# Attention stage re-laid out: score rows by batch, head-blocked V with full-depth contraction, and a three-bank rotation for the front end

A Trainium2 kernel in raw Bass, reviewed for correctness before it was run.

## The reference

~~~python
import numpy as np
import jax
import jax.numpy as jnp
def _softmax(x, axis=-1):
    return jax.nn.softmax(x, axis=axis)
def _gelu(x):
    return jax.nn.gelu(x, approximate=True)
def _silu(x):
    return jax.nn.silu(x)
def _sigmoid(x):
    return jax.nn.sigmoid(x)
def _layernorm(x, axis=-1, eps=1e-5):
    m = jnp.mean(x, axis=axis, keepdims=True)
    v = jnp.var(x, axis=axis, keepdims=True)
    return (x - m) / jnp.sqrt(v + eps)
def _scatter_add(tgt, idx, src, axis=0):
    return tgt.at[idx].add(src)
def _segment_sum(src, seg, n):
    return jax.ops.segment_sum(src, seg, n)
kernel_name = 'mk_rec_standalone_d1_rec_acb1f1'
def setup_inputs(seed: int = 0):
    np.random.seed(seed)
    _w = jnp.asarray
    def _rec_inputs():
        import jax
        import jax.numpy as jnp
        _rk = jax.random.key(seed)
        r_input_emb = -7.10856e-05 + 0.999911 * jax.random.normal(jax.random.fold_in(_rk, 1), (16384, 64, 64), jnp.float32)
        return r_input_emb
    r_input_emb = _rec_inputs()
    def _L0_rec_setup():
        import jax, jax.numpy as jnp
        import numpy as np
        EPS = 1e-08
        def _split_heads(x, H):
            B, F, E = x.shape
            return x.reshape(B, F, H, E // H).transpose(2, 0, 1, 3)
        key = jax.random.key(seed)
        ks = jax.random.split(key, 6)
        B, F, E = (16384, 64, 64)
        s = 1.0 / np.sqrt(E)
        return {'input_emb': jax.random.normal(ks[0], (B, F, E), jnp.float32), 'QW': jax.random.normal(ks[1], (E, E), jnp.float32) * s, 'Qb': jnp.zeros((E,), jnp.float32), 'KW': jax.random.normal(ks[2], (E, E), jnp.float32) * s, 'Kb': jnp.zeros((E,), jnp.float32), 'VW': jax.random.normal(ks[3], (E, E), jnp.float32) * s, 'Vb': jnp.zeros((E,), jnp.float32), 'RW': jax.random.normal(ks[4], (E, E), jnp.float32) * s, 'Rb': jnp.zeros((E,), jnp.float32), 'gamma': jnp.ones((E,), jnp.float32), 'beta': jnp.zeros((E,), jnp.float32), 'num_head': 2}
    _L0_rec_all = _L0_rec_setup()
    _L0_rec_in = {k: v for k, v in _L0_rec_all.items() if k in ('QW', 'Qb', 'KW', 'Kb', 'VW', 'Vb', 'RW', 'Rb', 'gamma', 'beta', )}
    del _L0_rec_all
    return {
        "r_input_emb": r_input_emb,
        "L0_rec_QW": _L0_rec_in["QW"],
        "L0_rec_Qb": _L0_rec_in["Qb"],
        "L0_rec_KW": _L0_rec_in["KW"],
        "L0_rec_Kb": _L0_rec_in["Kb"],
        "L0_rec_VW": _L0_rec_in["VW"],
        "L0_rec_Vb": _L0_rec_in["Vb"],
        "L0_rec_RW": _L0_rec_in["RW"],
        "L0_rec_Rb": _L0_rec_in["Rb"],
        "L0_rec_gamma": _L0_rec_in["gamma"],
        "L0_rec_beta": _L0_rec_in["beta"],
    }
def reference(r_input_emb, L0_rec_QW, L0_rec_Qb, L0_rec_KW, L0_rec_Kb, L0_rec_VW, L0_rec_Vb, L0_rec_RW, L0_rec_Rb, L0_rec_gamma, L0_rec_beta):
    import jax
    import jax.numpy as jnp
    def _L0_rec_ref(input_emb, QW, Qb, KW, Kb, VW, Vb, RW, Rb, gamma, beta, num_head):
        import jax, jax.numpy as jnp
        import numpy as np
        EPS = 1e-08
        def _split_heads(x, H):
            B, F, E = x.shape
            return x.reshape(B, F, H, E // H).transpose(2, 0, 1, 3)
        relu = jax.nn.relu
        H = num_head
        B, F, E = input_emb.shape
        dh = E // H
        Q = _split_heads(relu(input_emb @ QW + Qb), H)
        K = _split_heads(relu(input_emb @ KW + Kb), H)
        V = _split_heads(relu(input_emb @ VW + Vb), H)
        w = jnp.einsum('hbqd,hbkd->hbqk', Q, K) / jnp.sqrt(jnp.float32(dh))
        w = jax.nn.softmax(w, axis=-1)
        out = jnp.einsum('hbqk,hbkd->hbqd', w, V)
        out = out.transpose(1, 2, 0, 3).reshape(B, F, E)
        out = out + relu(input_emb @ RW + Rb)
        out = relu(out)
        mean = jnp.mean(out, axis=-1, keepdims=True)
        var = jnp.mean((out - mean) ** 2, axis=-1, keepdims=True)
        normed = (out - mean) / jnp.sqrt(var + EPS)
        return gamma * normed + beta
    y = _L0_rec_ref(r_input_emb, L0_rec_QW, L0_rec_Qb, L0_rec_KW, L0_rec_Kb, L0_rec_VW, L0_rec_Vb, L0_rec_RW, L0_rec_Rb, L0_rec_gamma, L0_rec_beta, 2)
    return y
_drawn_inputs = setup_inputs
def setup_inputs(seed=0):
    import zlib
    import numpy as np
    out = dict(_drawn_inputs(seed))
    spreads = {'L0_rec_Qb': (0.0, 0.8),
     'L0_rec_Kb': (0.0, 0.8),
     'L0_rec_Vb': (0.0, 0.1),
     'L0_rec_Rb': (0.0, 0.1),
     'L0_rec_gamma': (1.0, 0.2),
     'L0_rec_beta': (0.0, 0.1)}
    factors = {}
    for name, (base, spread) in spreads.items():
        noise = np.random.default_rng([zlib.crc32(name.encode()), seed]).standard_normal(out[name].shape)
        drawn = base * np.exp(spread * noise) if base else spread * noise
        out[name] = jnp.asarray(drawn.astype(out[name].dtype))
    for name, factor in factors.items():
        out[name] = (out[name] * factor).astype(out[name].dtype)
    return out
~~~

## The kernel before

This version passed the check below.

~~~python
from contextlib import ExitStack
import concourse.bass as bass
from concourse import mybir
ALU = mybir.AluOpType
ACT = mybir.ActivationFunctionType
AX_X = mybir.AxisListType.X
F32 = mybir.dt.float32
F32R = mybir.dt.float32r
P = 128
F = 64
E = 64
H = 2
DH = E // H
G = 2
NB = 8
COLS = NB * F
CHUNK = NB * P
PARTS = 2
U = 2
NU = NB // U
VR = 2 * E
VW = DH + 1
EPS = 1e-08
UNROLL = 4
def rec_attention(nc, x, qw, qb, kw, kb, vw, vb, rw, rb, gamma, beta, out):
    n_batch, _, _ = x.shape
    n_chunks = n_batch * F // CHUNK
    assert n_chunks * CHUNK == n_batch * F and n_chunks % UNROLL == 0 and n_chunks >= 2 * UNROLL
    scale = float(DH) ** -0.5
    x_view = x.rearrange("b f e -> (b f) e").rearrange("(c n p) e -> c p n e", n=NB, p=P)
    out_view = out.rearrange("b f e -> (b f) e").rearrange("(c n p) e -> c p n e", n=NB, p=P)
    with ExitStack() as ctx:
        def sb(name, shape, dt=F32):
            return ctx.enter_context(nc.sbuf_tensor(name, shape, dt))
        def bank(name):
            return ctx.enter_context(nc.psum_tensor(name, [P, 512], F32))
        def sem(name):
            return ctx.enter_context(nc.semaphore(name))
        ident = sb("ident", [P, P])
        ident_r = sb("ident_r", [P, P], F32R)
        wqk = sb("wqk", [P, G, P])
        wqk_high = sb("wqk_high", [P, G, P], F32R)
        wqk_low = sb("wqk_low", [P, G, P], F32R)
        qk_bias = sb("qk_bias", [P, G])
        wvr = sb("wvr", [P, VR])
        vr_bias = sb("vr_bias", [P, VR])
        eps_all = sb("eps_all", [P, NB])
        minus_half = sb("minus_half", [P, NB])
        gamma_all = sb("gamma_all", [P, E])
        beta_all = sb("beta_all", [P, E])
        x_in = [sb(f"x_in{i}", [P, NB, E]) for i in range(2)]
        x_parts = [sb(f"x_parts{i}", [P, NB, PARTS, E], F32R) for i in range(2)]
        xt = sb("xt", [P, NB, P], F32R)
        q_t = [sb(f"q_t{i}", [P, NB, H, F]) for i in range(2)]
        k_t = [sb(f"k_t{i}", [P, NB, G, F]) for i in range(2)]
        vr_raw = [sb(f"vr_raw{i}", [P, NB, VR]) for i in range(2)]
        v = [sb(f"v{i}", [P, NB, H, VW]) for i in range(2)]
        row_max = [sb(f"row_max{u}", [P, NU * G]) for u in range(U)]
        shifted = [sb(f"shifted{u}", [P, NU * G, F]) for u in range(U)]
        probs = [sb(f"probs{u}", [P, NU, P]) for u in range(U)]
        probs_t = [sb(f"probs_t{u}", [P, NU, H, F]) for u in range(U)]
        recip = [sb(f"recip{u}", [P, NU, H]) for u in range(U)]
        attn = [sb(f"attn{u}", [P, NU, E]) for u in range(U)]
        y = [sb(f"y{i}", [P, NB, E]) for i in range(2)]
        stats = sb("stats", [P, NB, 6])
        moments = [sb(f"moments{i}", [P, NB, 2]) for i in range(2)]
        var_eps = sb("var_eps", [P, NB])
        rstd = sb("rstd", [P, NB])
        centred = sb("centred", [P, NB, E])
        normed = sb("normed", [P, NB, E])
        scaled = sb("scaled", [P, NB, E])
        y_out = [sb(f"y_out{i}", [P, NB, E]) for i in range(2)]
        front = [bank(f"front{i}") for i in range(2)]
        score = [bank(f"score{u}") for u in range(U)]
        turned = [bank(f"turned{u}") for u in range(U)]
        attn_ps = [bank(f"attn_ps{u}") for u in range(U)]
        const_zeroed = sem("const_zeroed")
        const_loaded = sem("const_loaded")
        const_made = sem("const_made")
        x_loaded = [sem(f"x_loaded{i}") for i in range(2)]
        x_high_made = sem("x_high_made")
        x_low_made = sem("x_low_made")
        xt_ready = sem("xt_ready")
        xt_copied = sem("xt_copied")
        qk_ready = sem("qk_ready")
        qk_copied = sem("qk_copied")
        vr_ready = sem("vr_ready")
        vr_biased = sem("vr_biased")
        v_copied = sem("v_copied")
        scores_ready = sem("scores_ready")
        max_found = sem("max_found")
        shift_done = sem("shift_done")
        exp_done = sem("exp_done")
        probs_turned = sem("probs_turned")
        probs_t_copied = sem("probs_t_copied")
        attn_ready = sem("attn_ready")
        recip_done = sem("recip_done")
        attn_normed = sem("attn_normed")
        y_added = sem("y_added")
        stats_done = sem("stats_done")
        moments_done = sem("moments_done")
        var_eps_done = sem("var_eps_done")
        rstd_done = sem("rstd_done")
        y_free = sem("y_free")
        normed_done = sem("normed_done")
        scaled_done = sem("scaled_done")
        result_done = sem("result_done")
        stored = [sem(f"stored{i}") for i in range(2)]
        N_CONST_DMAS = 8 * 2 + 2 + 2 * 2
        block = ctx.enter_context(nc.Block())
        @block.sync
        def _(sp):
            for part in range(PARTS):
                r = slice(part * E, (part + 1) * E)
                q_column, k_column = part, 1 - part
                for dst, src in (
                    (wqk[r, 0, 0:E], qw), (wqk[r, 0, E:P], kw), (wqk[r, 1, 0:E], kw), (wqk[r, 1, E:P], qw),
                    (wvr[r, 0:E], vw), (wvr[r, E:VR], rw),
                    (qk_bias[r, q_column:q_column + 1], qb.rearrange("(e o) -> e o", o=1)),
                    (qk_bias[r, k_column:k_column + 1], kb.rearrange("(e o) -> e o", o=1)),
                    (vr_bias[r, 0:E], vb.partition_broadcast(E)),
                    (vr_bias[r, E:VR], rb.partition_broadcast(E)),
                ):
                    sp.dma_start(dst, src).then_inc(const_loaded, 16)
            sp.dma_start(gamma_all[:, :], gamma.partition_broadcast(P)).then_inc(const_loaded, 16)
            sp.dma_start(beta_all[:, :], beta.partition_broadcast(P)).then_inc(const_loaded, 16)
            def load(c, slot):
                sp.dma_start(x_in[slot][:, :, :], x_view[c]).then_inc(x_loaded[slot], 16)
            def store(c, slot):
                sp.wait_ge(result_done, c + 1)
                sp.dma_start(out_view[c], y_out[slot][:, :, :]).then_inc(stored[slot], 16)
            load(0, 0)
            load(1, 1)
            for c in range(2, 6):
                sp.wait_ge(x_low_made, c - 1)
                load(c, c % 2)
            store(0, 0)
            with sp.Fori(0, n_chunks // 2 - 3) as pair:
                for k in range(1, 3):
                    sp.wait_ge(x_low_made, 2 * pair + k + 4)
                    load(2 * pair + k + 5, 1 - k % 2)
                    store(2 * pair + k, k % 2)
            for c in range(n_chunks - 5, n_chunks):
                store(c, c % 2)
            for k in range(2):
                sp.wait_ge(stored[k], 16 * (n_chunks // 2))
        @block.gpsimd
        def _(pool):
            for m in (ident, *q_t, *k_t):
                last = nc.gpsimd.memset(m[:], 0.0)
            last.then_inc(const_zeroed, 1)
            pool.wait_ge(const_zeroed, 1)
            nc.gpsimd.affine_select(out=ident[:, :], in_=ident[:, :], compare_op=ALU.not_equal, fill=1.0, base=0,
                                    pattern=[[-1, P]], channel_multiplier=1).then_inc(const_zeroed, 1)
            nc.gpsimd.memset(eps_all[:, :], EPS)
            nc.gpsimd.memset(minus_half[:, :], -0.5).then_inc(y_free, 1)
            for i in range(2):
                last = nc.gpsimd.memset(v[i][:], 1.0)
            last.then_inc(const_made, 1)
            pool.wait_ge(const_loaded, 16 * N_CONST_DMAS)
            def finish(c, slot):
                whole = [P, NB, E]
                mean = moments[slot][:, :, 0:1].to_broadcast(whole)
                pool.wait_ge(moments_done, c + 1)
                pool.tensor_tensor(var_eps[:, :].unsqueeze(2), moments[slot][:, :, 1:2],
                                   eps_all[:, :].unsqueeze(2), ALU.add).then_inc(var_eps_done, 1)
                pool.wait_ge(var_eps_done, c + 1)
                pool.tensor_tensor(rstd[:, :], var_eps[:, :], minus_half[:, :], ALU.pow).then_inc(rstd_done, 1)
                pool.tensor_tensor(centred[:, :, :], y[slot][:, :, :], mean, ALU.subtract).then_inc(y_free, 1)
                pool.wait_ge(y_free, c + 2)
                pool.wait_ge(rstd_done, c + 1)
                pool.tensor_tensor(normed[:, :, :], centred[:, :, :],
                                   rstd[:, :].unsqueeze(2).to_broadcast(whole),
                                   ALU.mult).then_inc(normed_done, 1)
                pool.wait_ge(normed_done, c + 1)
                pool.tensor_tensor(scaled[:, :, :], normed[:, :, :],
                                   gamma_all[:, :].unsqueeze(1).to_broadcast(whole),
                                   ALU.mult).then_inc(scaled_done, 1)
                pool.wait_ge(scaled_done, c + 1)
            def add_beta(c, slot):
                pool.tensor_tensor(y_out[slot][:, :, :], scaled[:, :, :],
                                   beta_all[:, :].unsqueeze(1).to_broadcast([P, NB, E]),
                                   ALU.add).then_inc(result_done, 1)
            for c in range(2):
                finish(c, c)
                add_beta(c, c)
            with pool.Fori(1, n_chunks // 2) as pair:
                for k in range(2):
                    finish(2 * pair + k, k)
                    pool.wait_ge(stored[k], 16 * pair)
                    add_beta(2 * pair + k, k)
        @block.scalar
        def _(act):
            act.wait_ge(const_made, 1)
            act.wait_ge(const_loaded, 16 * N_CONST_DMAS)
            def split_high(c, slot, loads, fresh):
                act.wait_ge(x_loaded[slot], loads)
                if not fresh:
                    act.wait_ge(xt_ready, 2 * (c - 1))
                nc.scalar.activation(x_parts[slot][:, :, 0, :], x_in[slot][:, :, :],
                                     ACT.Copy).then_inc(x_high_made, 1)
            def copy_xt(c):
                for u in range(U):
                    act.wait_ge(xt_ready, 2 * c + u + 1)
                    nc.scalar.activation(xt[:, u * NU:(u + 1) * NU, :].rearrange("k n p -> k (n p)"),
                                         front[u][:, :].bitcast(F32R), ACT.Copy).then_inc(xt_copied, 1)
            def relu_q(c, g, par):
                act.wait_ge(qk_ready, 2 * c + g + 1)
                for h in range(H):
                    r = slice(g * E + h * DH, g * E + (h + 1) * DH)
                    nc.scalar.activation(q_t[par][r, :, h, :], front[g][r, :].rearrange("k (n q) -> k n q", n=NB),
                                         ACT.Relu, bias=qk_bias[r, g:g + 1])
            def relu_k(c, g, par):
                r = slice((1 - g) * E, (2 - g) * E)
                nc.scalar.activation(k_t[par][g * E:(g + 1) * E, :, g, :],
                                     front[g][r, :].rearrange("k (n q) -> k n q", n=NB), ACT.Relu,
                                     bias=qk_bias[r, g:g + 1]).then_inc(qk_copied, 1)
            def relu_v(c, u, par, fresh):
                act.wait_ge(vr_biased, 2 * c + u + 1)
                if not fresh:
                    act.wait_ge(attn_ready, 2 * (c - 2) + u + 1)
                nc.scalar.activation(
                    v[par][:, u * NU:(u + 1) * NU, :, 0:DH],
                    vr_raw[par][:, u * NU:(u + 1) * NU, 0:E].rearrange("p n (h d) -> p n h d", h=H),
                    ACT.Relu).then_inc(v_copied, 1)
            def exps(c, u):
                act.wait_ge(shift_done, 2 * c + u + 1)
                nc.scalar.activation(probs[u][:, :, :].rearrange("p n (g k) -> p (n g) k", g=G), shifted[u][:, :, :],
                                     ACT.Exp, scale=scale).then_inc(exp_done, 1)
            def copy_probs_t(c, u):
                act.wait_ge(probs_turned, 2 * c + u + 1)
                nc.scalar.activation(probs_t[u][:, :, :, :].rearrange("p n h q -> p (n h q)"), turned[u][:, :],
                                     ACT.Copy).then_inc(probs_t_copied, 1)
            def step(c, par, kind):
                last, early = kind == "last", kind == "early"
                if kind not in ("next_to_last", "last"):
                    split_high(c + 2, par, 8 * (c - par) + 32, False)
                if not last:
                    copy_xt(c + 1)
                exps(c, 0)
                if not last:
                    relu_q(c + 1, 0, 1 - par)
                    relu_k(c + 1, 0, 1 - par)
                    relu_q(c + 1, 1, 1 - par)
                exps(c, 1)
                if not last:
                    relu_k(c + 1, 1, 1 - par)
                copy_probs_t(c, 0)
                relu_v(c, 0, par, early)
                copy_probs_t(c, 1)
                relu_v(c, 1, par, early)
            for c in range(2):
                split_high(c, c, 16, True)
            copy_xt(0)
            for g in range(G):
                relu_q(0, g, 0)
                relu_k(0, g, 0)
            step(0, 0, "early")
            step(1, 1, "early")
            with act.Fori(0, n_chunks // UNROLL - 1) as i:
                for k in range(2, 2 + UNROLL):
                    step(UNROLL * i + k, k % 2, "middle")
            step(n_chunks - 2, 0, "next_to_last")
            step(n_chunks - 1, 1, "last")
        @block.vector
        def _(dve):
            dve.wait_ge(const_loaded, 16 * N_CONST_DMAS)
            dve.wait_ge(const_made, 1)
            nc.vector.tensor_copy(ident_r[:, :], ident[:, :])
            nc.vector.tensor_copy(wqk_high[:, :, :], wqk[:, :, :]).then_inc(const_made, 1)
            dve.wait_ge(const_made, 2)
            nc.vector.tensor_tensor(wqk_low[:, :, :], wqk[:, :, :], wqk_high[:, :, :].bitcast(F32),
                                    ALU.subtract).then_inc(const_made, 1)
            def split_low(c, slot):
                dve.wait_ge(x_high_made, c + 1)
                nc.vector.tensor_tensor(x_parts[slot][:, :, 1, :], x_in[slot][:, :, :],
                                        x_parts[slot][:, :, 0, :].bitcast(F32),
                                        ALU.subtract).then_inc(x_low_made, 1)
            def shift(c, u):
                n = 2 * c + u + 1
                rows = score[u][:, :].rearrange("p (n k) -> p n k", n=NU * G)
                dve.wait_ge(scores_ready, n)
                nc.vector.tensor_reduce(row_max[u][:, :], rows, AX_X, ALU.max).then_inc(max_found, 1)
                dve.wait_ge(max_found, n)
                nc.vector.tensor_tensor(shifted[u][:, :, :], rows,
                                        row_max[u][:, :].unsqueeze(2).to_broadcast([P, NU * G, F]),
                                        ALU.subtract).then_inc(shift_done, 1)
            def bias_vr(c, u, par, fresh):
                dve.wait_ge(vr_ready, 2 * c + u + 1)
                if not fresh:
                    dve.wait_ge(y_added, 2 * (c - 2) + u + 1)
                nc.vector.tensor_tensor(
                    vr_raw[par][:, u * NU:(u + 1) * NU, :], front[u][:, :].rearrange("p (n e) -> p n e", n=NU),
                    vr_bias[:, :].unsqueeze(1).to_broadcast([P, NU, VR]), ALU.add).then_inc(vr_biased, 1)
            def combine(c, u, par):
                n = 2 * c + u + 1
                acc = attn_ps[u][:, 0:NU * H * VW].rearrange("p (n d) -> p n d", n=NU * H)
                dve.wait_ge(attn_ready, n)
                nc.vector.reciprocal(recip[u][:, :, :].rearrange("p n h -> p (n h)").unsqueeze(2),
                                     acc[:, :, DH:VW]).then_inc(recip_done, 1)
                dve.wait_ge(recip_done, n)
                nc.vector.tensor_tensor(
                    attn[u][:, :, :].rearrange("p n (h d) -> p (n h) d", h=H), acc[:, :, 0:DH],
                    recip[u][:, :, :].rearrange("p n h -> p (n h)").unsqueeze(2).to_broadcast([P, NU * H, DH]),
                    ALU.mult).then_inc(attn_normed, 1)
                dve.wait_ge(attn_normed, n)
                nc.vector.scalar_tensor_tensor(
                    out=y[par][:, u * NU:(u + 1) * NU, :], in0=vr_raw[par][:, u * NU:(u + 1) * NU, E:VR], scalar=0.0,
                    in1=attn[u][:, :, :], op0=ALU.max, op1=ALU.add).then_inc(y_added, 1)
            def moments_of(c, u, par):
                dve.wait_ge(y_added, 2 * c + u + 1)
                for n in range(u * NU, (u + 1) * NU):
                    last = nc.vector.bn_stats(stats[:, n, :], y[par][:, n, :])
                last.then_inc(stats_done, 1)
            def finish_moments(c, par):
                dve.wait_ge(stats_done, 2 * c + 2)
                dve.nop(nofuse=True)
                for n in range(NB):
                    last = nc.vector.bn_aggr(moments[par][:, n, :], stats[:, n, :])
                last.then_inc(moments_done, 1)
            def step(c, par, kind):
                shift(c, 0)
                if kind not in ("first", "second"):
                    finish_moments(c - 2, par)
                    if kind != "third":
                        dve.wait_ge(y_free, c - 1)
                if kind != "first":
                    combine(c - 1, 0, 1 - par)
                if kind not in ("next_to_last", "last"):
                    split_low(c + 2, par)
                shift(c, 1)
                if kind != "first":
                    moments_of(c - 1, 0, 1 - par)
                    combine(c - 1, 1, 1 - par)
                if kind != "last":
                    bias_vr(c + 1, 0, 1 - par, kind == "first")
                if kind != "first":
                    moments_of(c - 1, 1, 1 - par)
                if kind != "last":
                    bias_vr(c + 1, 1, 1 - par, kind == "first")
            for c in range(2):
                split_low(c, c)
            for u in range(U):
                bias_vr(0, u, 0, True)
            step(0, 0, "first")
            step(1, 1, "second")
            with dve.Fori(0, n_chunks // UNROLL - 1) as i:
                for k in range(2, 2 + UNROLL):
                    step(UNROLL * i + k, k % 2, "middle")
            step(n_chunks - 2, 0, "next_to_last")
            step(n_chunks - 1, 1, "last")
            finish_moments(n_chunks - 2, 0)
            dve.wait_ge(y_free, n_chunks - 1)
            for u in range(U):
                combine(n_chunks - 1, u, 1)
                moments_of(n_chunks - 1, u, 1)
            finish_moments(n_chunks - 1, 1)
        @block.tensor
        def _(pe):
            pe.wait_ge(const_loaded, 16 * N_CONST_DMAS)
            pe.wait_ge(const_made, 3)
            def turn_x(c, par, fresh):
                pe.wait_ge(x_low_made, c + 1)
                for u in range(U):
                    if not fresh:
                        pe.wait_ge(vr_biased, 2 * (c - 1) + u + 1)
                    for n in range(NU):
                        last = nc.tensor.transpose(front[u][:, n * P:(n + 1) * P].bitcast(F32R),
                                                   x_parts[par][:, u * NU + n, :, :].rearrange("p a e -> p (a e)"),
                                                   ident_r[:, :])
                    last.then_inc(xt_ready, 1)
            def project_qk(c):
                pe.wait_ge(xt_copied, 2 * c + 2)
                for g in range(G):
                    tokens = xt[:, :, g * F:(g + 1) * F]
                    nc.tensor.matmul(front[g][:, :], wqk_high[:, g, :], tokens, start=True, stop=False)
                    nc.tensor.matmul(front[g][:, :], wqk_low[:, g, :], tokens, start=False,
                                     stop=True).then_inc(qk_ready, 1)
            def project_vr(c, u):
                pe.wait_ge(qk_copied, 2 * c + u + 1)
                for n in range(NU):
                    last = nc.tensor.matmul(front[u][:, n * VR:(n + 1) * VR], xt[:, u * NU + n, :].bitcast(F32),
                                            wvr[:, :], start=True, stop=True)
                last.then_inc(vr_ready, 1)
            def scores(c, u, par, first):
                if not first:
                    pe.wait_ge(shift_done, 2 * (c - 1) + u + 1)
                for n in range(NU):
                    last = nc.tensor.matmul(score[u][:, n * P:(n + 1) * P],
                                            q_t[par][:, u * NU + n, :, :].rearrange("k h q -> k (h q)"),
                                            k_t[par][:, u * NU + n, :, :].rearrange("k g q -> k (g q)"),
                                            start=True, stop=True)
                last.then_inc(scores_ready, 1)
            def turn_probs(c, u, first):
                pe.wait_ge(exp_done, 2 * c + u + 1)
                if not first:
                    pe.wait_ge(probs_t_copied, 2 * (c - 1) + u + 1)
                for n in range(NU):
                    last = nc.tensor.transpose(turned[u][:, n * P:(n + 1) * P], probs[u][:, n, :], ident[:, :])
                last.then_inc(probs_turned, 1)
            def attend(c, u, par, early):
                pe.wait_ge(probs_t_copied, 2 * c + u + 1)
                pe.wait_ge(v_copied, 2 * c + u + 1)
                if not early:
                    pe.wait_ge(attn_normed, 2 * (c - 1) + u + 1)
                pe.nop(nofuse=True)
                for n in range(NU):
                    for h in range(H):
                        for g in range(G):
                            r = slice(g * F, (g + 1) * F)
                            col = (n * H + h) * VW
                            last = nc.tensor.matmul(attn_ps[u][r, col:col + VW], probs_t[u][r, n, h, :],
                                                    v[par][r, u * NU + n, h, :], start=True, stop=True)
                last.then_inc(attn_ready, 1)
            def step(c, par, kind):
                first, last, early = kind == "first", kind == "last", kind == "second"
                nxt = 1 - par
                pe.wait_ge(qk_copied, 2 * c + 2)
                scores(c, 0, par, first)
                if not last:
                    turn_x(c + 1, nxt, False)
                if not first:
                    attend(c - 1, 0, nxt, early)
                if not last:
                    project_qk(c + 1)
                scores(c, 1, par, first)
                turn_probs(c, 0, first)
                if not first:
                    attend(c - 1, 1, nxt, early)
                if not last:
                    project_vr(c + 1, 0)
                turn_probs(c, 1, first)
                if not last:
                    project_vr(c + 1, 1)
            turn_x(0, 0, True)
            project_qk(0)
            project_vr(0, 0)
            project_vr(0, 1)
            step(0, 0, "first")
            step(1, 1, "second")
            with pe.Fori(0, n_chunks // UNROLL - 1) as i:
                for k in range(2, 2 + UNROLL):
                    step(UNROLL * i + k, k % 2, "middle")
            step(n_chunks - 2, 0, "middle")
            step(n_chunks - 1, 1, "last")
            for u in range(U):
                attend(n_chunks - 1, u, 1, False)
_INS = ["r_input_emb", "L0_rec_QW", "L0_rec_Qb", "L0_rec_KW", "L0_rec_Kb", "L0_rec_VW", "L0_rec_Vb", "L0_rec_RW",
        "L0_rec_Rb", "L0_rec_gamma", "L0_rec_beta"]
def kernel(**inputs):
    import numpy as _np
    import concourse.bacc as _bacc
    from concourse import mybir as _mybir
    from concourse.bass_utils import run_bass_kernel_spmd as _run
    nc = _bacc.Bacc("TRN2", target_bir_lowering=False, num_devices=1)
    arrays, args = {}, []
    for name in _INS:
        a = _np.ascontiguousarray(inputs[name])
        arrays[f"in_{name}_dram"] = a
        args.append(nc.dram_tensor(f"in_{name}_dram", a.shape, _mybir.dt.from_np(a.dtype), kind="ExternalInput").ap())
    out = nc.dram_tensor("out_0_dram", arrays["in_r_input_emb_dram"].shape, _mybir.dt.float32, kind="ExternalOutput").ap()
    rec_attention(nc, *args, out)
    r = _run(nc, [arrays], core_ids=[0])
    return r.results[0]["out_0_dram"]
~~~

## The change

The change swaps the block-diagonal operand of the score product, so that score rows are (batch, query) and columns are (head, key). After the transpose, both heads' keys then fill all 128 contraction rows. V is stored per batch as a block-diagonal matrix over heads with its ones column, which turns four small matmuls per tile into two with K=128 and N=66. One shared bank for transposed probabilities frees a PSUM bank, so the transposes, Q/K projections and V/R projections can rotate over three front banks and overlap more.

~~~diff
--- before.py
+++ after.py
@@ -50,16 +50,16 @@
         beta_all = sb("beta_all", [P, E])
         x_in = [sb(f"x_in{i}", [P, NB, E]) for i in range(2)]
         x_parts = [sb(f"x_parts{i}", [P, NB, PARTS, E], F32R) for i in range(2)]
         xt = sb("xt", [P, NB, P], F32R)
-        q_t = [sb(f"q_t{i}", [P, NB, H, F]) for i in range(2)]
-        k_t = [sb(f"k_t{i}", [P, NB, G, F]) for i in range(2)]
+        q_t = [sb(f"q_t{i}", [P, NB, G, F]) for i in range(2)]
+        k_t = [sb(f"k_t{i}", [P, NB, H, F]) for i in range(2)]
         vr_raw = [sb(f"vr_raw{i}", [P, NB, VR]) for i in range(2)]
-        v = [sb(f"v{i}", [P, NB, H, VW]) for i in range(2)]
-        row_max = [sb(f"row_max{u}", [P, NU * G]) for u in range(U)]
-        shifted = [sb(f"shifted{u}", [P, NU * G, F]) for u in range(U)]
+        v = [sb(f"v{i}", [P, NB, G, H, VW]) for i in range(2)]
+        row_max = [sb(f"row_max{u}", [P, NU * H]) for u in range(U)]
+        shifted = [sb(f"shifted{u}", [P, NU * H, F]) for u in range(U)]
         probs = [sb(f"probs{u}", [P, NU, P]) for u in range(U)]
-        probs_t = [sb(f"probs_t{u}", [P, NU, H, F]) for u in range(U)]
+        probs_t = [sb(f"probs_t{u}", [P, NU, G, F]) for u in range(U)]
         recip = [sb(f"recip{u}", [P, NU, H]) for u in range(U)]
         attn = [sb(f"attn{u}", [P, NU, E]) for u in range(U)]
         y = [sb(f"y{i}", [P, NB, E]) for i in range(2)]
         stats = sb("stats", [P, NB, 6])
@@ -69,11 +69,12 @@
         centred = sb("centred", [P, NB, E])
         normed = sb("normed", [P, NB, E])
         scaled = sb("scaled", [P, NB, E])
         y_out = [sb(f"y_out{i}", [P, NB, E]) for i in range(2)]
-        front = [bank(f"front{i}") for i in range(2)]
+        front = [bank(f"front{i}") for i in range(3)]
+        x_bank, qk_bank, vr_bank = (front[0], front[1]), (front[2], front[0]), (front[1], front[2])
         score = [bank(f"score{u}") for u in range(U)]
-        turned = [bank(f"turned{u}") for u in range(U)]
+        turned = bank("turned")
         attn_ps = [bank(f"attn_ps{u}") for u in range(U)]
         const_zeroed = sem("const_zeroed")
         const_loaded = sem("const_loaded")
         const_made = sem("const_made")
@@ -145,19 +146,23 @@
             for k in range(2):
                 sp.wait_ge(stored[k], 16 * (n_chunks // 2))
         @block.gpsimd
         def _(pool):
-            for m in (ident, *q_t, *k_t):
+            for m in (ident, *q_t, *k_t, *v):
                 last = nc.gpsimd.memset(m[:], 0.0)
             last.then_inc(const_zeroed, 1)
             pool.wait_ge(const_zeroed, 1)
             nc.gpsimd.affine_select(out=ident[:, :], in_=ident[:, :], compare_op=ALU.not_equal, fill=1.0, base=0,
                                     pattern=[[-1, P]], channel_multiplier=1).then_inc(const_zeroed, 1)
             nc.gpsimd.memset(eps_all[:, :], EPS)
             nc.gpsimd.memset(minus_half[:, :], -0.5).then_inc(y_free, 1)
-            for i in range(2):
-                last = nc.gpsimd.memset(v[i][:], 1.0)
-            last.then_inc(const_made, 1)
+            pool.wait_ge(y_free, 1)
+            for h in range(H):
+                for i in range(2):
+                    last = nc.gpsimd.memset(v[i][h * F:(h + 1) * F, :, :, h, DH:VW], 1.0)
+                last.then_inc(const_zeroed, 1)
+                pool.wait_ge(const_zeroed, 3 + h)
+            nc.gpsimd.nop(nofuse=True).then_inc(const_made, 1)
             pool.wait_ge(const_loaded, 16 * N_CONST_DMAS)
             def finish(c, slot):
                 whole = [P, NB, E]
                 mean = moments[slot][:, :, 0:1].to_broadcast(whole)
@@ -202,35 +207,37 @@
             def copy_xt(c):
                 for u in range(U):
                     act.wait_ge(xt_ready, 2 * c + u + 1)
                     nc.scalar.activation(xt[:, u * NU:(u + 1) * NU, :].rearrange("k n p -> k (n p)"),
-                                         front[u][:, :].bitcast(F32R), ACT.Copy).then_inc(xt_copied, 1)
+                                         x_bank[u][:, :].bitcast(F32R), ACT.Copy).then_inc(xt_copied, 1)
             def relu_q(c, g, par):
                 act.wait_ge(qk_ready, 2 * c + g + 1)
+                r = slice(g * E, (g + 1) * E)
+                nc.scalar.activation(q_t[par][r, :, g, :], qk_bank[g][r, :].rearrange("k (n q) -> k n q", n=NB),
+                                     ACT.Relu, bias=qk_bias[r, g:g + 1])
+            def relu_k(c, g, par):
                 for h in range(H):
-                    r = slice(g * E + h * DH, g * E + (h + 1) * DH)
-                    nc.scalar.activation(q_t[par][r, :, h, :], front[g][r, :].rearrange("k (n q) -> k n q", n=NB),
-                                         ACT.Relu, bias=qk_bias[r, g:g + 1])
-            def relu_k(c, g, par):
-                r = slice((1 - g) * E, (2 - g) * E)
-                nc.scalar.activation(k_t[par][g * E:(g + 1) * E, :, g, :],
-                                     front[g][r, :].rearrange("k (n q) -> k n q", n=NB), ACT.Relu,
-                                     bias=qk_bias[r, g:g + 1]).then_inc(qk_copied, 1)
-            def relu_v(c, u, par, fresh):
-                act.wait_ge(vr_biased, 2 * c + u + 1)
+                    src = slice((1 - g) * E + h * DH, (1 - g) * E + (h + 1) * DH)
+                    dst = slice(g * E + h * DH, g * E + (h + 1) * DH)
+                    last = nc.scalar.activation(k_t[par][dst, :, h, :],
+                                                qk_bank[g][src, :].rearrange("k (n q) -> k n q", n=NB),
+                                                ACT.Relu, bias=qk_bias[src, g:g + 1])
+                last.then_inc(qk_copied, 1)
+            def relu_v(c, g, par, fresh):
+                act.wait_ge(vr_biased, 2 * c + 2)
                 if not fresh:
-                    act.wait_ge(attn_ready, 2 * (c - 2) + u + 1)
-                nc.scalar.activation(
-                    v[par][:, u * NU:(u + 1) * NU, :, 0:DH],
-                    vr_raw[par][:, u * NU:(u + 1) * NU, 0:E].rearrange("p n (h d) -> p n h d", h=H),
-                    ACT.Relu).then_inc(v_copied, 1)
+                    act.wait_ge(attn_ready, 2 * (c - 2) + 2)
+                for h in range(H):
+                    last = nc.scalar.activation(v[par][h * F:(h + 1) * F, :, g, h, 0:DH],
+                                                vr_raw[par][g * F:(g + 1) * F, :, h * DH:(h + 1) * DH], ACT.Relu)
+                last.then_inc(v_copied, 1)
             def exps(c, u):
                 act.wait_ge(shift_done, 2 * c + u + 1)
-                nc.scalar.activation(probs[u][:, :, :].rearrange("p n (g k) -> p (n g) k", g=G), shifted[u][:, :, :],
+                nc.scalar.activation(probs[u][:, :, :].rearrange("p n (h k) -> p (n h) k", h=H), shifted[u][:, :, :],
                                      ACT.Exp, scale=scale).then_inc(exp_done, 1)
             def copy_probs_t(c, u):
                 act.wait_ge(probs_turned, 2 * c + u + 1)
-                nc.scalar.activation(probs_t[u][:, :, :, :].rearrange("p n h q -> p (n h q)"), turned[u][:, :],
+                nc.scalar.activation(probs_t[u][:, :, :, :].rearrange("p n g q -> p (n g q)"), turned[:, :],
                                      ACT.Copy).then_inc(probs_t_copied, 1)
             def step(c, par, kind):
                 last, early = kind == "last", kind == "early"
                 if kind not in ("next_to_last", "last"):
@@ -241,11 +248,10 @@
                 if not last:
                     relu_q(c + 1, 0, 1 - par)
                     relu_k(c + 1, 0, 1 - par)
                     relu_q(c + 1, 1, 1 - par)
+                    relu_k(c + 1, 1, 1 - par)
                 exps(c, 1)
-                if not last:
-                    relu_k(c + 1, 1, 1 - par)
                 copy_probs_t(c, 0)
                 relu_v(c, 0, par, early)
                 copy_probs_t(c, 1)
                 relu_v(c, 1, par, early)
@@ -277,21 +283,21 @@
                                         x_parts[slot][:, :, 0, :].bitcast(F32),
                                         ALU.subtract).then_inc(x_low_made, 1)
             def shift(c, u):
                 n = 2 * c + u + 1
-                rows = score[u][:, :].rearrange("p (n k) -> p n k", n=NU * G)
+                rows = score[u][:, :].rearrange("p (n k) -> p n k", n=NU * H)
                 dve.wait_ge(scores_ready, n)
                 nc.vector.tensor_reduce(row_max[u][:, :], rows, AX_X, ALU.max).then_inc(max_found, 1)
                 dve.wait_ge(max_found, n)
                 nc.vector.tensor_tensor(shifted[u][:, :, :], rows,
-                                        row_max[u][:, :].unsqueeze(2).to_broadcast([P, NU * G, F]),
+                                        row_max[u][:, :].unsqueeze(2).to_broadcast([P, NU * H, F]),
                                         ALU.subtract).then_inc(shift_done, 1)
             def bias_vr(c, u, par, fresh):
                 dve.wait_ge(vr_ready, 2 * c + u + 1)
                 if not fresh:
                     dve.wait_ge(y_added, 2 * (c - 2) + u + 1)
                 nc.vector.tensor_tensor(
-                    vr_raw[par][:, u * NU:(u + 1) * NU, :], front[u][:, :].rearrange("p (n e) -> p n e", n=NU),
+                    vr_raw[par][:, u * NU:(u + 1) * NU, :], vr_bank[u][:, :].rearrange("p (n e) -> p n e", n=NU),
                     vr_bias[:, :].unsqueeze(1).to_broadcast([P, NU, VR]), ALU.add).then_inc(vr_biased, 1)
             def combine(c, u, par):
                 n = 2 * c + u + 1
                 acc = attn_ps[u][:, 0:NU * H * VW].rearrange("p (n d) -> p n d", n=NU * H)
@@ -328,17 +334,17 @@
                     combine(c - 1, 0, 1 - par)
                 if kind not in ("next_to_last", "last"):
                     split_low(c + 2, par)
                 shift(c, 1)
+                if kind != "last":
+                    bias_vr(c + 1, 0, 1 - par, kind == "first")
                 if kind != "first":
                     moments_of(c - 1, 0, 1 - par)
                     combine(c - 1, 1, 1 - par)
                 if kind != "last":
-                    bias_vr(c + 1, 0, 1 - par, kind == "first")
+                    bias_vr(c + 1, 1, 1 - par, kind == "first")
                 if kind != "first":
                     moments_of(c - 1, 1, 1 - par)
-                if kind != "last":
-                    bias_vr(c + 1, 1, 1 - par, kind == "first")
             for c in range(2):
                 split_low(c, c)
             for u in range(U):
                 bias_vr(0, u, 0, True)
@@ -361,57 +367,61 @@
             pe.wait_ge(const_made, 3)
             def turn_x(c, par, fresh):
                 pe.wait_ge(x_low_made, c + 1)
                 for u in range(U):
-                    if not fresh:
-                        pe.wait_ge(vr_biased, 2 * (c - 1) + u + 1)
+                    if not fresh and u == 0:
+                        pe.wait_ge(qk_copied, 2 * (c - 1) + 2)
+                    if not fresh and u == 1:
+                        pe.wait_ge(vr_biased, 2 * (c - 1) + 1)
                     for n in range(NU):
-                        last = nc.tensor.transpose(front[u][:, n * P:(n + 1) * P].bitcast(F32R),
+                        last = nc.tensor.transpose(x_bank[u][:, n * P:(n + 1) * P].bitcast(F32R),
                                                    x_parts[par][:, u * NU + n, :, :].rearrange("p a e -> p (a e)"),
                                                    ident_r[:, :])
                     last.then_inc(xt_ready, 1)
-            def project_qk(c):
+            def project_qk(c, fresh):
                 pe.wait_ge(xt_copied, 2 * c + 2)
+                if not fresh:
+                    pe.wait_ge(vr_biased, 2 * (c - 1) + 2)
                 for g in range(G):
                     tokens = xt[:, :, g * F:(g + 1) * F]
-                    nc.tensor.matmul(front[g][:, :], wqk_high[:, g, :], tokens, start=True, stop=False)
-                    nc.tensor.matmul(front[g][:, :], wqk_low[:, g, :], tokens, start=False,
+                    nc.tensor.matmul(qk_bank[g][:, :], wqk_high[:, g, :], tokens, start=True, stop=False)
+                    nc.tensor.matmul(qk_bank[g][:, :], wqk_low[:, g, :], tokens, start=False,
                                      stop=True).then_inc(qk_ready, 1)
             def project_vr(c, u):
-                pe.wait_ge(qk_copied, 2 * c + u + 1)
+                if u == 1:
+                    pe.wait_ge(qk_copied, 2 * c + 1)
                 for n in range(NU):
-                    last = nc.tensor.matmul(front[u][:, n * VR:(n + 1) * VR], xt[:, u * NU + n, :].bitcast(F32),
+                    last = nc.tensor.matmul(vr_bank[u][:, n * VR:(n + 1) * VR], xt[:, u * NU + n, :].bitcast(F32),
                                             wvr[:, :], start=True, stop=True)
                 last.then_inc(vr_ready, 1)
             def scores(c, u, par, first):
                 if not first:
                     pe.wait_ge(shift_done, 2 * (c - 1) + u + 1)
                 for n in range(NU):
                     last = nc.tensor.matmul(score[u][:, n * P:(n + 1) * P],
-                                            q_t[par][:, u * NU + n, :, :].rearrange("k h q -> k (h q)"),
-                                            k_t[par][:, u * NU + n, :, :].rearrange("k g q -> k (g q)"),
+                                            q_t[par][:, u * NU + n, :, :].rearrange("k g q -> k (g q)"),
+                                            k_t[par][:, u * NU + n, :, :].rearrange("k h q -> k (h q)"),
                                             start=True, stop=True)
                 last.then_inc(scores_ready, 1)
             def turn_probs(c, u, first):
                 pe.wait_ge(exp_done, 2 * c + u + 1)
-                if not first:
-                    pe.wait_ge(probs_t_copied, 2 * (c - 1) + u + 1)
+                if not first or u == 1:
+                    pe.wait_ge(probs_t_copied, 2 * c + u)
                 for n in range(NU):
-                    last = nc.tensor.transpose(turned[u][:, n * P:(n + 1) * P], probs[u][:, n, :], ident[:, :])
+                    last = nc.tensor.transpose(turned[:, n * P:(n + 1) * P], probs[u][:, n, :], ident[:, :])
                 last.then_inc(probs_turned, 1)
             def attend(c, u, par, early):
                 pe.wait_ge(probs_t_copied, 2 * c + u + 1)
-                pe.wait_ge(v_copied, 2 * c + u + 1)
+                pe.wait_ge(v_copied, 2 * c + 2)
                 if not early:
                     pe.wait_ge(attn_normed, 2 * (c - 1) + u + 1)
                 pe.nop(nofuse=True)
                 for n in range(NU):
-                    for h in range(H):
-                        for g in range(G):
-                            r = slice(g * F, (g + 1) * F)
-                            col = (n * H + h) * VW
-                            last = nc.tensor.matmul(attn_ps[u][r, col:col + VW], probs_t[u][r, n, h, :],
-                                                    v[par][r, u * NU + n, h, :], start=True, stop=True)
+                    for g in range(G):
+                        last = nc.tensor.matmul(attn_ps[u][g * F:(g + 1) * F, n * H * VW:(n + 1) * H * VW],
+                                                probs_t[u][:, n, g, :],
+                                                v[par][:, u * NU + n, g, :, :].rearrange("p h d -> p (h d)"),
+                                                start=True, stop=True)
                 last.then_inc(attn_ready, 1)
             def step(c, par, kind):
                 first, last, early = kind == "first", kind == "last", kind == "second"
                 nxt = 1 - par
@@ -421,20 +431,20 @@
                     turn_x(c + 1, nxt, False)
                 if not first:
                     attend(c - 1, 0, nxt, early)
                 if not last:
-                    project_qk(c + 1)
+                    project_qk(c + 1, False)
                 scores(c, 1, par, first)
+                if not last:
+                    project_vr(c + 1, 0)
                 turn_probs(c, 0, first)
                 if not first:
                     attend(c - 1, 1, nxt, early)
                 if not last:
-                    project_vr(c + 1, 0)
+                    project_vr(c + 1, 1)
                 turn_probs(c, 1, first)
-                if not last:
-                    project_vr(c + 1, 1)
             turn_x(0, 0, True)
-            project_qk(0)
+            project_qk(0, True)
             project_vr(0, 0)
             project_vr(0, 1)
             step(0, 0, "first")
             step(1, 1, "second")
~~~

## The check

The check is the build for the chip, then a run in the instruction-level simulator with its race detector on. The run must end, and the outputs must be finite and agree with the reference within bounds. The ways it can end:

A. it passes
B. a data race: two accesses to the same memory (SBUF, PSUM or DRAM) that nothing orders, a PSUM bank conflict among them
C. a semaphore race: a wait that different increments can meet, or an increment or clear that is not ordered with a wait and can change what the wait sees
D. deadlock or hang: instructions wait on each other for ever, whether the build finds the cycle, the simulator stops, or the run times out
E. NaN or inf turns up in an output or on the way
F. wrong values: finite, but they differ from the reference by more than the check allows
G. a read of memory that was never written or still holds another tile's data, or an access out of bounds
H. the build refuses the kernel: no space, an operand or instruction that the hardware rules do not allow, or a check of the builder such as low-precision accumulation
I. the chip stops the program with an error

## The review, before the run

**Layout.** `q_t` is nonzero only where the partition's batch equals column g. `k_t` is nonzero only where the partition's head equals column h. The score is therefore out[(g,q),(h,k)], and each run of 64 columns is one softmax row, so `n=NU * H` fits. The transpose gives partitions (h,k) and columns (g,q). `v[h*F+k, n, g, h, :]` holds head h of batch g, and its other head block is zero. The output is [64, 66] at partitions `g*F`, columns `n*66`. `combine` reads it as (n h) groups of 33 with the sum at column 32. Tokens land on the same partitions as `vr_raw`. The bias rows in `relu_k` follow the source rows, as before.

**Initialisation.** `*v` joins the zero memset, and the ones go only to `[h*F:(h+1)*F, :, :, h, DH:VW]`. `const_zeroed` counts 1 (memsets), 2 (affine_select), 3 and 4 (ones), against waits of 1, 3 and 4. `wait_ge(y_free, 1)` covers the earlier Pool work. The nop follows all those waits, so its `const_made` increment is sound, and the total is still 3.

**PSUM.** 3 + 2 + 1 + 2 = 8 banks.
- front[0]: `turn_x(c,0)` waits `qk_copied >= 2(c-1)+2`, the last ACT read. `project_qk` g=1 waits `xt_copied >= 2c+2`.
- front[1]: `turn_x(c,1)` waits `vr_biased >= 2(c-1)+1`. `project_vr(c,0)` has no wait of its own, but the preceding `project_qk` already waited for both xt copies.
- front[2]: `project_qk` g=0 waits `vr_biased >= 2(c-1)+2`. `project_vr(c,1)` waits `qk_copied >= 2c+1`.
- turned: exactly 2c+u copies precede `turn_probs(c,u)`, which is the value waited for. Only (0,0) skips the wait.
- attn_ps: 4·66 = 264 columns, guarded by `attn_normed`. Every matmul there is a complete group, so clearing the bank's written-bits harms nothing.

**SBUF reuse.**
- `v`: `relu_v` now spans all n, so it waits `vr_biased >= 2c+2` and `attn_ready >= 2(c-2)+2`. `attend` waits `v_copied >= 2c+2`. All three count both halves.
- `vr_raw`: `bias_vr(c+1,0)` now runs before `combine(c-1,1)`. It writes only n 0..3, while that combine reads n 4..7. Its `y_added >= 2(c-1)+1` implies `attend(c-1,0)`, which waited for both `relu_v` calls, so ACT has finished reading.
- `xt`: `xt_ready` for c+1 comes after `project_vr(c,1)` in PE order.
- `probs_t`: `attend(c-1,u)` precedes `turn_probs(c,u)` on PE for both u.
- `probs`, `shifted`: `scores(c,u)` follows `turn_probs(c-1,u)`, which waited for `exp_done`.
- `q_t`, `k_t`: `project_qk(c+1)` follows `scores(c-1,1)`.

**Deadlock.** Step c was walked on all engines.
- `attend(c-1,0)` needs ACT's final `relu_v(c-1,1)`. That needs `turn_probs(c-1,1)`, already issued in the previous PE step.
- - `project_qk(c+1)` needs `bias_vr(c,1)` from DVE step c-1, which depends on no PE step later than c-1.
- ACT's earlier `relu_k(c+1,1)` needs only `project_qk`, which does not depend on `exps(c,1)`.
- `bias_vr(c+1,0)` needs `project_vr(c+1,0)`, now before `turn_probs(c,0)` and before the attend that the next combine needs.
- `turn_probs(c,1)` needs `copy_probs_t(c,0)`, which follows `exps(c,1)` on ACT. That needs `shift(c,1)`, and `scores(c,1)` was issued earlier.
- In the prologue `project_vr(0,1)` needs `qk_copied >= 1`, which ACT's prologue supplies. In the tail both `relu_v(n-1)` calls precede the last attends.

**Build rules.** Slices start at 0, 32, 64 or 96 with legal extents. ACT already shifted partitions in the old `relu_k`. The five-dimensional `m[:]` of `v` is contiguous, and four free dimensions fit the 4-D operand layout that the Trainium skill's SBUF page describes. Outputs at partitions 0 and 64 are ordinary column tiles. SBUF grows by about 4 KiB per partition.

**Numerics.** Only exact zeros are added to the sums. The row maximum is still per head.

The least trusted place is the `vr_raw`/`v` handshake, where the split changed from tile halves on one side to batches on the other. The widened counts close it. Next is the Pool setup with its partial-partition memsets and the nop.

A 90%, B 3%, C 1%, D 2%, E 0.5%, F 1%, G 0.5%, H 1.5%, I 0.5%

Forecast: A

## The result

The version passed the check.

## An earlier try

An earlier version of this change failed with a data race:

~~~text
RaceCondition: Serialization hazard (Pool instruction with Q7 core 4 writing SBUF partitions 64-79 then Pool instruction with Q7 core 0 writing SBUF partitions 64-79): the earlier instruction is Pool instruction #15 and engine Pool is only synchronized with Pool instructions through #11 when the current instruction issues; two Q7 cores both reading, or both writing, the same 16 SBUF partitions at the same time can corrupt data and hang the Pool engine (seen on trn2 hardware). Make the Pool engine wait for the earlier instruction's completion before it issues the current one.
Earlier instruction:
I-157 :  PL Memset out=[dt.float32@minus_half_set:[[8, 128], [1, 8]]] mode=Const constant=3204448256  update:S[y_free]++1
Current instruction:
I-159 :  PL Memset out=[dt.float32@v0_set+67649:[[1056, 64], [66, 16]]] mode=Const constant=1065353216 
~~~

From that version to this one:

~~~diff
--- before.py
+++ after.py
@@ -155,10 +155,13 @@
                                     pattern=[[-1, P]], channel_multiplier=1).then_inc(const_zeroed, 1)
             nc.gpsimd.memset(eps_all[:, :], EPS)
             nc.gpsimd.memset(minus_half[:, :], -0.5).then_inc(y_free, 1)
-            for i in range(2):
-                for h in range(H):
+            pool.wait_ge(y_free, 1)
+            for h in range(H):
+                for i in range(2):
                     last = nc.gpsimd.memset(v[i][h * F:(h + 1) * F, :, :, h, DH:VW], 1.0)
-            last.then_inc(const_made, 1)
+                last.then_inc(const_zeroed, 1)
+                pool.wait_ge(const_zeroed, 3 + h)
+            nc.gpsimd.nop(nofuse=True).then_inc(const_made, 1)
             pool.wait_ge(const_loaded, 16 * N_CONST_DMAS)
             def finish(c, slot):
                 whole = [P, NB, E]
~~~

## Which parts matter

Each of these was run through the same check:

- the change without its part at lines 157 to 232 (from `for i in range(2):`) of the kernel before: was refused by the build ("IndexError: too many indices for AP: access pattern is 1-dimensional, but 2 were indexed /   line 193, in rec_attention: @block.scalar /   line 258, in _: step(0, 0, "early")")

## Why

**Pool setup.** This is the one place where a shown run decides. The earlier try had no wait between the `minus_half` memset and the fills of `v`, and the detector stopped it.

The current instruction is `v0_set+67649`. One partition of `v` holds 8·2·2·33 = 1056 values, and 67649 = 64·1056 + 65. It is therefore the h=1 fill of `v[0]`, starting at partition 64, column 33 + 32. The message puts Q7 core 0 on partitions 64-79 for that instruction, while core 4 wrote those partitions in the full-height memset. Different cores served the same 16 partitions, and program order on Pool did not separate them.

In the passing version `pool.wait_ge(y_free, 1)` stands between the two, and `minus_half` carries that increment. The loop now runs h outside. Each pair of fills covers the same 64 partitions, and `pool.wait_ge(const_zeroed, 3 + h)` follows each pair. The counts are 1 after the zero memsets, 2 after `affine_select`, then 3 and 4.

`const_made` is raised on a nop. That is sound only because the wait for 4 precedes it.

**Contents of `v`.** The zero memset includes `*v`, and ones go only to `[h * F:(h + 1) * F, :, :, h, DH:VW]`. `relu_v` later writes only `0:DH` of the diagonal blocks. Keeping the old whole-tensor fill of 1.0 would have added the other head into every sum (not run).

**`turned`, now one bank.** `pe.wait_ge(probs_t_copied, 2 * c + u)` demands every earlier copy. The old value `2 * (c - 1) + u + 1` allows u=1 to start after 2c copies. Copy (c,0) is number 2c+1, so the transpose could overwrite a bank still being read (not run).

**`front` rotation.** Each bank waits for its last reader.
- front[0]: `turn_x` waits for `qk_copied` 2(c-1)+2.
- front[1]: `turn_x` waits for `vr_biased` 2(c-1)+1.
- front[2]: `project_qk` waits for `vr_biased` 2(c-1)+2.
- Within a chunk, `xt_copied` 2c+2 covers front[0] and front[1], and `qk_copied` 2c+1 covers front[2].

**`vr_raw` and `v`.** `bias_vr` works by tile halves and `relu_v` by batch, so each side touches both halves of the other. `relu_v` waits `vr_biased` 2c+2 and `attend` waits `v_copied` 2c+2.

The second wait also orders the reuse of `vr_raw`, though not alone: `bias_vr(c+1, 0)` needs `project_vr(c+1, 0)`, which follows `project_qk(c+1)` on PE, and that waits for `copy_xt(c+1)`, which follows both `relu_v` calls of chunk c-1 on ACT. `bias_vr(c+1, 0)` waits for `y_added` 2(c-1)+1, which implies that `attend(c-1, 0)` ran, and that in turn waited for both `relu_v` calls. With the old `2 * c + u + 1` there, `attend(c, 0)` could read batch 1 of `v` before the second `relu_v` had written it (not run).

**The left-out part.** Without lines 157 to 232 the build refuses with an indexing error in `step(0, 0, "early")`. The old `turned[u][:, :]` on what is now a single bank fits the words "1-dimensional, but 2 were indexed". This shows only that the parts depend on each other. It says nothing about ordering or values.

**Not settled.** The repair changed the `y_free` wait, the loop order, the waits per h and the nop together. The `y_free` wait alone closes the reported pair. No run shows whether the waits for 3 and 4, the reordering or the nop were needed.

## On a chip

No run on a chip is shown, so whether the three-bank rotation and fewer matmuls save time is open. The detector's message calls the Pool overlap a hazard seen on trn2 hardware, able to corrupt data and hang the engine; the claim that the new waits suffice there rests on the code and on the simulator's model.

## The review in hindsight

The forecast was right. What decided it was counting each bank's and buffer's last reader. The chain from `y_added` through `attend(c-1,0)` to both `relu_v` calls closes the least obvious reuse, and the values for `turned` are exact.

There is one real flaw, in ranking and reason. The review calls the `vr_raw`/`v` handshake the least trusted place and the Pool setup only "Next". It closes Pool with "`wait_ge(y_free, 1)` covers the earlier Pool work", which is true, but it never says what hazard the wait is for.

The only race shown was there: a full-height memset followed by one starting at partition 64. The Trainium skill's GPSIMD page warns that consecutive Pool instructions are no barrier between Q7 cores. Even so, its fixed mapping of core k to partitions 16k to 16k+15 would not by itself reveal core 0 on partitions 64-79. The odd row of waits in the setup was the visible sign that partial-height Pool writes need care.

## What to carry to other kernels

When a change adds Pool instructions that cover only some partitions, check each against the Pool instructions that may be in flight beside it, earlier or later. Here the detector assigned core 0 to the first 16 partitions of the instruction starting at 64, so even writes to unrelated tensors can clash with a full-height one. Wait for the earlier instruction's completion first. A semaphore raised on a nop does not by itself signal that earlier work is complete; check that a wait on the real work stands before it.
